# A change to a kernel

A Trainium2 kernel in raw Bass. Each change is traced through the code before it is run; then its result is given, and at the end why.

## The inputs

From the reference program:

~~~python
kernel_name = 'mk_conv_attn_hybrid_d2_conv_nhwc128_r2_56ab4b'
~~~

The reference program's inputs, by name, type and shape:

~~~text
x: float32 [2, 32, 32, 64]
L0_conv_w_qkv: float32 [64, 192]
L0_conv_b_qkv: float32 [192]
L0_conv_rpb: float32 [4, 13, 13]
L0_conv_w_proj: float32 [64, 64]
L0_conv_b_proj: float32 [64]
L1_attn_ln_weight: float32 [64]
L1_attn_ln_bias: float32 [64]
L1_ffn_ffn_w1: float32 [33, 19, 64, 256]
L1_ffn_ffn_b1: float32 [33, 19, 256]
L1_ffn_ffn_w2: float32 [33, 19, 256, 64]
L1_ffn_ffn_b2: float32 [33, 19, 64]
L1_ffn_wq: float32 [33, 19, 64, 64]
L1_ffn_wk: float32 [33, 19, 64, 64]
L1_ffn_wv: float32 [33, 19, 64, 64]
L1_ffn_wo: float32 [33, 19, 64, 64]
L1_ffn_attn_mask: bool [33, 19]
L1_ffn_ffn_mask: bool [33, 19]
~~~

## The kernel

This version passes the check below. Parts that the changes do not touch are left out, as marked.

~~~python
import concourse.bass as bass
from concourse import mybir
from concourse.alu_op_type import AluOpType as ALU
from contextlib import ExitStack
F32 = mybir.dt.float32
F32R = mybir.dt.float32r
I32 = mybir.dt.int32
U32 = mybir.dt.uint32
U8 = mybir.dt.uint8
ACT = mybir.ActivationFunctionType
AX = mybir.AxisListType
B, IMG, C = 2, 32, 64
N = IMG * IMG
NT = N // 128
NH, KW = 4, 7
HD = C // NH
RW = 2 * KW - 1
WIN = KW * IMG
OUTSIDE = 1.0e30
NB, NOPS = 33, 19
HID = 256
DEAD = 1000.0
FIRST, REST = {}, {}
# ... lines 24 to 31 left out
REC = {"w1": (0, HID), "w2": (HID, HID + 2 * C), "b1": (HID + 2 * C, HID + 2 * C + 2), "b2": (HID + 2 * C + 2, HID + 2 * C + 3)}
NREC = HID + 2 * C + 3
PAD = IMG
def laid_out(i):
# ... lines 36 to 39 left out
    def put(name, v):
        to, cols = (first, FIRST) if name in FIRST else (rest, REST)
        lo, hi = cols[name]
        to[:v.shape[0], lo:hi] = v.reshape(v.shape[0], hi - lo)
    def diagonal(w):
        w = w.reshape(C, -1, C)
        out = np.zeros((B, C, w.shape[1], B, C), np.float32)
        for b in range(B):
            out[b, :, :, b, :] = w
        return out.reshape(B * C, -1)
# ... lines 50 to 63 left out
    put("qkb", np.tile(i["L0_conv_b_qkv"][:2 * C].reshape(2, C).T, (B, 1)))
# ... lines 65 to 82 left out
def first_row(r):
    return min(max(r - KW // 2, 0), IMG - KW)
ROWS = 8
GROUPS = IMG // ROWS
LANES = ROWS * IMG
def slot(r, kr):
    return kr - r + (KW // 2 if r // ROWS < GROUPS - 1 else KW - 1)
SLOTS = max(slot(r, first_row(r) + KW - 1) for r in range(IMG)) + 1
def key_rows(g):
    for kr in range(IMG):
        qs = [q for q in range(ROWS * g, ROWS * g + ROWS) if first_row(q) <= kr < first_row(q) + KW]
        if qs:
            yield kr, qs[0], len(qs)
def build(nc, x_tok, x_chan, first, rest, rec, rpb, masks, wq, wk, wv, wo, out):
    ctx = ExitStack()
    with ctx:
        def sb(name, shape, dt=F32):
            return ctx.enter_context(nc.sbuf_tensor(name, shape, dt))
        def sem(name):
            return ctx.enter_context(nc.semaphore(name))
        sfirst = sb("sfirst", [128, FIRST["all"][1]])
        srest = sb("srest", [128, REST["all"][1]])
        def kc(name, rows=128):
            t, cols = (sfirst, FIRST) if name in FIRST else (srest, REST)
            lo, hi = cols[name]
            return t[0:rows, lo:hi]
        ident = kc("ident")
# ... lines 110 to 114 left out
        bias = sb("bias", [128, RW, IMG])
        gstat = sb("gstat", [128, 2, 6])
        gmv = sb("gmv", [128, 2])
        gtmp = sb("gtmp", [128, 6])
        qbm = sb("qbm", [128, B * NH])
        gnT = sb("gnT", [128, N])
        kT = sb("kT", [128, N])
# ... lines 122 to 133 left out
        t1 = sb("t1", [128, NT, B, C])
        cen = sb("cen", [128, NT, B, C])
        minus_half = sb("minus_half", [128, 1])
        bst = sb("bst", [128, NT * B, 6])
        mv = sb("mv", [128, NT * B, 2])
        sd = sb("sd", [128, 2, NT * B])
        rstd = sb("rstd", [128, NT * B])
        rs = sb("rs", [128, 4, NT * B])
        xh = sb("xh", [128, B, N], F32R)
        xl = sb("xl", [128, B, N], F32R)
        xa = sb("xa", [128, B, N], F32R)
        sim1 = sb("sim1", [128, NT * N])
        rsum = sb("rsum", [128, B * NT])
        rinv = sb("rinv", [128, B * NT])
# ... lines 148 to 167 left out
        dia = vbd[:, 0:NT, :, :].rearrange("p t b c -> p t (b c)")
# ... lines 169 to 172 left out
        t2 = flatp[:, 0:N].rearrange("p (t b c) -> p t b c", **tokens)
# ... lines 174 to 180 left out
        H = att[:, :]
        xn2 = sim1[:, 0:2 * NT * B * C].rearrange("p (t b w) -> p t b w", t=NT, b=B)
# ... lines 183 to 185 left out
        PS = ctx.enter_context(nc.psum_tensor("PS", [128, 8 * 512], F32))
        def bank(i, n=1):
            return PS[:, 512 * i:512 * (i + n)]
# ... lines 189 to 193 left out
        pe_nT, pe_sim, pe_rB, pe_u, pe_y = sem("pe_nT"), sem("pe_sim"), sem("pe_rB"), sem("pe_u"), sem("pe_y")
        pe_hT, pe_row, pe_z, pe_h, pe_oT = sem("pe_hT"), sem("pe_row"), sem("pe_z"), sem("pe_h"), sem("pe_oT")
        pe_aqkv, pe_asc, pe_atr, pe_ao, pe_ay = sem("pe_aqkv"), sem("pe_asc"), sem("pe_atr"), sem("pe_ao"), sem("pe_ay")
        chain, dve_zero, dve_rs = sem("chain"), sem("dve_zero"), sem("dve_rs")
# ... lines 198 to 201 left out
        dve_ve0, dve_ve1, dve_xn, dve_xa, dve_dia, dve_r, dve_xc, dve_y, dve_h0 = (
            sem("dve_ve0"), sem("dve_ve1"), sem("dve_xn"), sem("dve_xa"), sem("dve_dia"), sem("dve_r"), sem("dve_xc"),
            sem("dve_y"), sem("dve_h0"))
        h_ready, decided, w_live, dve_z, dve_o = sem("h_ready"), sem("decided"), sem("w_live"), sem("dve_z"), sem("dve_o")
        dve_aqkv, dve_amx, dve_apn, dve_apt, dve_ao = (sem("dve_aqkv"), sem("dve_amx"), sem("dve_apn"), sem("dve_apt"),
                                                       sem("dve_ao"))
        act_sd, act_q, act_k, act_p, act_rb = sem("act_sd"), sem("act_q"), sem("act_k"), sem("act_p"), sem("act_rb")
        act_sqrt, act_xh, act_e, act_f, act_us = (sem("act_sqrt"), sem("act_xh"), sem("act_e"),
                                                          sem("act_f"), sem("act_us"))
        act_z, act_ap = sem("act_z"), sem("act_ap")
        pool_xb, pool_d, pool_xn, pool_t1b, pool_t2, pool_h0 = sem("pool_xb"), sem("pool_d"), sem("pool_xn"), sem("pool_t1b"), sem("pool_t2"), sem("pool_h0")
        pool_links, act_v = sem("pool_links"), sem("act_v")
        aw_v = [w.rearrange("s o c d -> (s o) c d") for w in (wq, wk, wv, wo)]
        NQ = 2
        HALF = N // NQ
        def pending(eng, reg):
            k = eng.snap(reg, min_val=0, max_val=4 * NB - 1)
            return k
        def hold(eng, s, value):
            eng.wait_ge(s, value)
            eng.sem_inc(held, 1)
        block = ctx.enter_context(nc.Block())
        @block.sync
        def _(sp):
            sp.dma_start(xchan[:, :], x_chan).then_inc(d_x, 16)
            sp.dma_start(sfirst[:, :], first).then_inc(d_first, 16)
            for h in range(NH):
                src = bass.AP(rpb.tensor, rpb.offset + h * (RW * RW + 2 * PAD) + PAD + (KW - 1) - (IMG - 1),
                              [[1, IMG], [RW, RW], [1, IMG]])
                sp.dma_start(rawbias[IMG * h:IMG * h + IMG, :, :], src).then_inc(d_rpb, 16)
            sp.dma_start(srest[:, :], rest).then_inc(d_rest, 16)
            sp.dma_start(xtok[:, :, :, :], x_tok).then_inc(d_xtok, 16)
            sp.dma_start(m8[:, :, :], masks).then_inc(d_mask, 16)
            n = sp.alloc_register("sp_n")
            nf = sp.alloc_register("sp_nf")
            na = sp.alloc_register("sp_na")
            for r in (n, nf, na):
                sp.reg_mov(r, 0)
            key = sp.alloc_register("sp_key")
            sp.wait_ge(decided, 1)
            sp.reg_load(key, ctl[0:1, 0:1])
            with sp.While(lambda: sp.snap(key) < 4 * NB):
                k = pending(sp, key)
                op = sp.value_load(ix8[0:1, 0:1], min_val=0, max_val=NOPS - 1)
                row = sp.snap((k // 4) * NOPS + op, min_val=0, max_val=NB * NOPS - 1)
                with sp.If(k % 2 == 1):
                    sp.wait_ge(pe_ay, sp.snap(na) * NQ + 1)
                    for i in range(4):
                        for b in range(B):
                            sp.dma_start(aw[C * b:C * b + C, i, b, :],
                                         aw_v[i][bass.ds(row, 1), :, :].rearrange("u c d -> (u c) d")).then_inc(d_aw, 16)
                    sp.reg_add(na, na, 1)
                with sp.If((k // 2) % 2 == 1):
                    sp.wait_ge(w_live, sp.snap(nf) + 1)
                    sp.dma_start(stage[:, :], rec[bass.ds(row, 1), :, :].rearrange("u p w -> (u p) w")).then_inc(d_w, 16)
                    sp.reg_add(nf, nf, 1)
                sp.reg_add(n, n, 1)
                hold(sp, decided, sp.snap(n) + 1)
                sp.reg_load(key, ctl[0:1, 0:1])
            for j in range(NQ):
                sp.wait_ge(dve_o, j + 1)
                sp.dma_start(out[:, 4 * j:4 * j + 4, :, :], cen[:, 4 * j:4 * j + 4, :, :]).then_inc(d_out, 16)
            sp.wait_ge(d_out, 16 * NQ)
        @block.gpsimd
        def _(pool):
            made = [0]
            def then(ins):
                made[0] += 1
                ins.then_inc(pool_links, 1)
                pool.wait_ge(pool_links, made[0])
            nc.gpsimd.memset(qbd[C:2 * C, :, 0, :, :], 0.0).then_inc(zeroed, 1)
            pool.wait_ge(zeroed, 1)
            nc.gpsimd.memset(vbd[:, :, :, :], 0.0).then_inc(zeroed, 1)
            pool.wait_ge(zeroed, 2)
            nc.gpsimd.memset(w1z[:, :, :], 0.0)
            nc.gpsimd.memset(aw[:, :, :, :], 0.0)
# ... lines 278 to 280 left out
            pool.sem_inc(zeroed, 1)
            pool.wait_ge(d_xtok, 16)
            pool.wait_ge(dve_brow, 1)
            nc.gpsimd.tensor_tensor(xtok[:, :, :, :].rearrange("p t b c -> p (t b) c"),
                                    xtok[:, :, :, :].rearrange("p t b c -> p (t b) c"),
                                    brow[:, :].unsqueeze(1).broadcast_to([128, NT * B, C]), ALU.add).then_inc(pool_xb, 1)
            def diagonals(g):
                pool.wait_ge(dve_ri, g + 1)
                if g >= 2:
                    pool.wait_ge(pe_rb, g - 1)
                for b in range(B):
                    ins = nc.gpsimd.tensor_tensor(
                        dinv[:, g % 2, b, :, :],
                        kc("eye32").unsqueeze(1).broadcast_to([128, ROWS, IMG]),
                        prinv[:, ROWS * g:ROWS * g + ROWS, b].unsqueeze(2).broadcast_to([128, ROWS, IMG]), ALU.mult)
                ins.then_inc(pool_d, 1)
            def norm1(g):
                cols = slice(4 * g, 4 * g + 4)
                pool.wait_ge(dve_rs, g + 1)
                then(nc.gpsimd.tensor_tensor(rs[:, 2:4, cols], rs[:, 0:2, cols],
                                             minus_half[:, 0:1].unsqueeze(2).broadcast_to([128, 2, 4]), ALU.pow))
                wide = [128, 4, C]
                flat = "p t b c -> p (t b) c"
                then(nc.gpsimd.tensor_tensor(cen[:, 2 * g:2 * g + 2, :, :].rearrange(flat), t1[:, 2 * g:2 * g + 2, :, :].rearrange(flat),
                                             mv[:, cols, 0].unsqueeze(2).broadcast_to(wide), ALU.subtract))
                nc.gpsimd.tensor_tensor(a[:, 2 * g:2 * g + 2, :, :].rearrange(flat), cen[:, 2 * g:2 * g + 2, :, :].rearrange(flat),
                                        rs[:, 2, cols].unsqueeze(2).broadcast_to(wide), ALU.mult)
                twice = [128, 4, 2, C]
                nc.gpsimd.tensor_tensor(xn2[:, 2 * g:2 * g + 2, :, :].rearrange("p t b (k c) -> p (t b) k c", k=2),
                                        cen[:, 2 * g:2 * g + 2, :, :].rearrange(flat).unsqueeze(2).broadcast_to(twice),
                                        rs[:, 3, cols].unsqueeze(2).unsqueeze(3).broadcast_to(twice), ALU.mult)
                pool.drain()
                pool.sem_inc(pool_xn, 1)
            diagonals(0)
# ... lines 315 to 321 left out
            nc.gpsimd.tensor_tensor(t1b[:, :, :, :].rearrange("p t b c -> p (t b) c"), t1[:, :, :, :].rearrange("p t b c -> p (t b) c"),
                                    kc("lnb").unsqueeze(1).broadcast_to([128, NT * B, C]), ALU.add).then_inc(pool_t1b, 1)
            wide = [128, NT // 2, C]
            def half(j):
                return slice(4 * j, 4 * j + 4), slice(4 * B * j, 4 * B * j + 4 * B, B)
            def inverse_root(n, cols):
                pool.wait_ge(dve_ve0, n)
                then(nc.gpsimd.tensor_tensor(rstd[:, cols], sd[:, 0, cols], minus_half[:, 0:1].broadcast_to([128, NT // 2]), ALU.pow))
            for j in range(NQ):
# ... lines 331 to 335 left out
                then(nc.gpsimd.tensor_tensor(of, of, kc("lnw").unsqueeze(1).broadcast_to(wide), ALU.mult))
                nc.gpsimd.tensor_tensor(t2[:, t, 0, :], of, t1b[:, t, 0, :], ALU.add).then_inc(pool_t2, 1)
            for j in range(NQ):
                t, cols = half(j)
                inverse_root(NQ + j + 1, cols)
                pool.wait_ge(pool_t2, j + 1)
                of = y[:, t, 0, :]
                then(nc.gpsimd.tensor_tensor(of, t2[:, t, 0, :], mv[:, cols, 0].unsqueeze(2).broadcast_to(wide), ALU.subtract))
                nc.gpsimd.tensor_tensor(xn[:, t, 0, :], of, rstd[:, cols].unsqueeze(2).broadcast_to(wide), ALU.mult).then_inc(pool_h0, 1)
        @block.tensor
        def _(pe):
# ... lines 347 to 349 left out
            nc.tensor.matmul(bank(2)[:, 0:1], kc("pairavg"), gmv[:, 0:1], start=True, stop=True).then_inc(pe_avg, 1)
            pe.wait_ge(dve_avg, 2)
            nc.tensor.matmul(bank(2)[:, 1:2], kc("pairavg"), gtmp[:, 1:2], start=True, stop=True).then_inc(pe_avg, 1)
# ... lines 353 to 359 left out
            def values(r):
                for h in range(NH):
                    ins = nc.tensor.matmul(bank(0, 2)[IMG * h:IMG * h + IMG, IMG * r:IMG * r + IMG],
                                           gnT[:, IMG * r:IMG * r + IMG],
                                           wqkv[:, 2, :].rearrange("p (b c) -> p b c", b=B)[:, :, HD * h:HD * h + HD],
                                           start=True, stop=True)
                if r % 16 == 15:
                    ins.then_inc(pe_v, 1)
            RING = (2, 3, 7)
            def scores(r):
                if r >= len(RING):
                    pe.wait_ge(dve_s, B * (r - len(RING) + 1))
                elif r == 2:
                    pe.wait_ge(act_k, 2)
                for b in range(B):
                    ins = nc.tensor.matmul(bank(RING[r % 3])[:, 256 * b:256 * b + WIN],
                                           qbd[:, r, b, :, :].rearrange("p h w -> p (h w)"),
                                           kT[:, IMG * first_row(r):IMG * first_row(r) + WIN],
                                           start=True, stop=True)
                ins.then_inc(pe_s, 1)
            def norms(g):
                pe.wait_ge(pool_d, g + 1)
                if g >= 1:
                    pe.wait_ge(dve_t1, g)
                    pe.wait_ge(act_rb, g)
                for b in range(B):
                    ins = nc.tensor.matmul(bank(6)[C * b:C * b + C, 0:LANES], kc("vmask")[:, 0:C],
                                           dinv[:, g % 2, b, :, :].rearrange("p r w -> p (r w)"), start=True, stop=True)
                ins.then_inc(pe_rb, 1)
            def weighted(g):
                pieces = list(key_rows(g))
                flat = probT[:, g % 2, :, :, :].rearrange("p r b w -> p (r b w)")
                for n, (kr, q, nq) in enumerate(pieces):
                    q0 = q - ROWS * g
                    for b in range(B):
                        base = (q0 * B + b) * SLOTS * IMG + slot(q, kr) * IMG
                        rhs = bass.AP(flat.tensor, flat.offset + base, [flat.ap[0], [(B * SLOTS - 1) * IMG, nq], [1, IMG]])
                        ins = nc.tensor.matmul(bank(4 + g % 2)[C * b:C * b + C, IMG * q0:IMG * (q0 + nq)],
                                               vbd[:, kr, b, :], rhs, start=n == 0, stop=n == len(pieces) - 1,
                                               skip_group_check=True)
                    if n == len(pieces) - 1:
                        ins.then_inc(pe_pv, 1)
                    yield
            def project(g):
                pe.wait_ge(dve_att, g + 1)
                pe.wait_ge(act_rb, g + 1)
                for t in (2 * g, 2 * g + 1):
                    ins = nc.tensor.matmul(bank(6)[:, LANES + 128 * (t % 2):LANES + 128 * (t % 2) + 128],
                                           att[:, 128 * t:128 * t + 128], wpr, start=True, stop=True)
                ins.then_inc(pe_pr, 1)
            def normal_tokens(j):
                pe.wait_ge(pool_xn, 2 * j + 2)
                for b in range(B):
                    for t in range(4 * j, 4 * j + 4):
                        to = bank(b) if j == 0 else bank(7 - b)
                        ins = nc.tensor.transpose(to[:, 128 * (t % 4):128 * (t % 4) + 128], xn2[:, t, b, :], ident)
                    ins.then_inc(pe_nT, 1)
            pe.wait_ge(d_rest, 16)
            nc.tensor.matmul(bank(3)[:, 0:C], kc("vb", C).broadcast_to([C, 128]), wpr[0:C, 0:C],
                             start=True, stop=True).then_inc(pe_vb, 1)
            for r in range(IMG // 2):
                values(r)
# ... lines 422 to 426 left out
            for r in range(IMG):
# ... lines 428 to 439 left out
                if rg == 3 and g >= 1:
                    for _ in work:
                        pass
                    pe.wait_ge(dve_t, 4 * g)
                    pe.wait_ge(act_v, min(g, 2))
                    if g == 1:
                        pe.wait_ge(act_q, 2)
# ... lines 447 to 455 left out
            for _ in work:
                pass
            project(GROUPS - 2)
            pe.wait_ge(dve_t, 4 * GROUPS)
            for _ in weighted(GROUPS - 1):
                pass
            norms(GROUPS - 1)
            normal_tokens(0)
            project(GROUPS - 1)
            pe.wait_ge(dve_t1, GROUPS)
            normal_tokens(1)
            def similarities(b, m):
                i = NT * b + m
                if m == 0:
                    pe.wait_ge(dve_xa, B + b + 1)
                if i >= 2:
                    pe.wait_ge(act_e, i - 1)
                for part, lhs in enumerate((xh, xl)):
                    for j in range(NQ):
                        ins = nc.tensor.matmul(bank(2 + 2 * (i % 2) + j), lhs[:, b, 128 * m:128 * m + 128],
                                               xa[:, b, HALF * j:HALF * j + HALF], start=part == 0, stop=part == 1)
                ins.then_inc(pe_sim, 1)
            def row_norms(b):
                pe.wait_ge(dve_dia, b + 1)
                if b == 1:
                    pe.wait_ge(act_e, B * NT)
                for j in range(NQ):
                    ins = nc.tensor.matmul(bank(2 * b + j), kc("ones"), dia[:, 4 * j:4 * j + 4, :].rearrange("p t n -> p (t n)"),
                                           start=True, stop=True)
                ins.then_inc(pe_rB, 1)
            def gathered(b, m, halves):
                i = NT * b + m
                pe.wait_ge(dve_r, i + 1)
                pe.wait_ge(act_f, i + 1)
                pe.wait_ge(dve_xc, i + 1)
                for j in halves:
                    cols = slice(HALF * j, HALF * j + HALF)
                    row, col = (rr[:, m % 4, cols], ff[:, m % 4, cols]) if b == 0 else (
                        sim1[:, N * m + HALF * j:N * m + HALF * j + HALF], big[:, N * m + HALF * j:N * m + HALF * j + HALF])
                    to = bank(6 - 2 * b + j)
                    nc.tensor.matmul(to[0:C, :], a[:, m, b, :], row, start=m == 0, stop=m == NT - 1)
                    ins = nc.tensor.matmul(to[C:2 * C, :], xc[:, b, m, :], col, start=m == 0, stop=m == NT - 1)
                if b == 0 or m == NT - 1:
                    ins.then_inc(pe_u, 1)
            def to_tokens(b, j, to):
                pe.wait_ge(act_us, NQ * b + j + 1)
                for t in range(4 * j, 4 * j + 4):
                    ins = nc.tensor.matmul(to[:, C * t:C * t + C], us[:, b, 128 * t:128 * t + 128], kc("fold"),
                                           start=True, stop=True)
                ins.then_inc(pe_y, 1)
            for m in range(NT):
                similarities(0, m)
            for m in range(4):
                similarities(1, m)
            row_norms(0)
            pe.wait_ge(dve_xa, 2 * B)
            for m in range(NT):
                if m == 0:
                    similarities(1, 4)
                if m < 3:
                    similarities(1, m + 5)
                gathered(0, m, range(NQ))
                if m == 4:
                    row_norms(1)
            pe.wait_ge(dve_r, NT)
            order = [(0, 0), (0, 1), (1, 0), (0, 2), (0, 3), (1, 1), (0, 4), (0, 5), (1, 2), (0, 6), (0, 7)]
            for j, m in order:
                gathered(1, m, (j,))
                if (j, m) == (0, 1):
                    for half in range(NQ):
                        to_tokens(0, half, bank(0))
            for m in range(3, NT):
# ... lines 528 to 538 left out
            def decide_row(count):
                pe.wait_ge(h_ready, count)
                nc.tensor.transpose(bank(1)[0:1, 0:C], H[0:C, 0:1], ident[0:C, 0:C]).then_inc(pe_row, 1)
            n, nf, na, hv = (pe.alloc_register(f"pe_{s}") for s in ("n", "nf", "na", "hv"))
            for r in (n, nf, na):
# ... lines 544 to 548 left out
            with pe.While(lambda: pe.snap(key) < 4 * NB):
# ... lines 550 to 591 left out
                with pe.If((k // 2) % 2 == 1):
# ... lines 593 to 595 left out
                    for j in range(NQ):
                        pe.wait_ge(h_ready, have + (j - 1))
                        for b in range(B):
                            for mc in range(2):
                                nc.tensor.matmul(bank(4 * j + 2 * b + mc), w1z[:, b, 128 * mc:128 * mc + 128],
                                                 H[:, HALF * j:HALF * j + HALF], start=True, stop=True).then_inc(pe_z, 1)
                            if (j, b) == (1, 0):
                                hold(pe, h_ready, have + 1)
                                decide_row(1)
                        pe.wait_ge(act_z, done * 6 + 4 * j + 2)
                        if j == 0:
                            pe.wait_ge(dve_z, done * 2 + 2)
# ... lines 608 to 624 left out
        @block.scalar
        def _(act):
            act.wait_ge(d_first, 16)
            nc.scalar.activation(gtmp[:, 5:6], kc("pairavg")[:, 0:1], ACT.Sqrt)
            act.wait_ge(dve_var, 1)
            nc.scalar.activation(gtmp[:, 3:4], gtmp[:, 2:3], ACT.Sqrt).then_inc(act_sd, 1)
            act.wait_ge(dve_qb, 1)
            def queries(j, h):
                rows = slice(IMG // 2 * j, IMG // 2 * (j + 1))
                ins = nc.scalar.activation(qbd[0:C, rows, 0, h, :], bank(4 + j)[0:C, :].rearrange("p (r w) -> p r w", w=IMG),
                                           ACT.Identity, scale=kc("qmask", C)[:, h:h + 1], bias=qbm[0:C, h:h + 1])
                if h == NH - 1:
                    ins.then_inc(act_q, 1)
            def values(c, h):
                if h == 0:
                    act.wait_ge(pe_v, c + 1)
                if (c, h) == (0, 0):
                    act.wait_ge(zeroed, 2)
                part = slice(IMG * h, IMG * h + IMG)
                ins = nc.scalar.activation(vbd[part, 16 * c:16 * c + 16, :, HD * h:HD * h + HD],
                                           bank(c)[part, :].rearrange("p (r b d) -> p r b d", b=B, d=HD), ACT.Copy)
                if h == NH - 1:
                    ins.then_inc(act_v, 1)
            def divisors(g):
                act.wait_ge(pe_rb, g + 1)
                if g >= 2:
                    act.wait_ge(dve_att, g - 1)
                nc.scalar.activation(rbs[:, g % 2, :], bank(6)[:, 0:LANES], ACT.Copy).then_inc(act_rb, 1)
            def high(n):
                act.wait_ge(pe_nT, n + 1)
                j, b = n // B, n % B
                nc.scalar.activation(xh[:, b, HALF * j:HALF * j + HALF], bank(b) if j == 0 else bank(7 - b),
                                     ACT.Copy).then_inc(act_xh, 1)
            act.wait_ge(pe_q, 1)
            for h in range(NH):
                queries(0, h)
# ... lines 661 to 680 left out
            for b in range(B):
                high(b)
            divisors(GROUPS - 1)
            for b in range(B):
                high(B + b)
            def expsim(b, m):
                i = NT * b + m
                act.wait_ge(pe_sim, i + 1)
                nc.scalar.activation(sims[b][:, N * m:N * m + N], bank(2 + 2 * (i % 2), 2), ACT.Exp, scale=2.0,
                                     accum_out=rsum[:, i:i + 1]).then_inc(act_e, 1)
            def expcol(b, m):
                i = NT * b + m
                act.wait_ge(dve_r, i + 1)
                if b == 0:
                    if m >= 4:
                        act.wait_ge(pe_u, m - 3)
                    to, of = ff[:, m % 4, :], rr[:, m % 4, :]
                else:
                    to, of = big[:, N * m:N * m + N], sim1[:, N * m:N * m + N]
                nc.scalar.activation(to, of, ACT.Exp, accum_out=csum[:, i:i + 1]).then_inc(act_f, 1)
            def take_sums(b, j):
                act.wait_ge(pe_u, NT if b == 0 else NT + j + 1)
                nc.scalar.activation(us[:, b, HALF * j:HALF * j + HALF], bank(6 - 2 * b + j), ACT.Copy).then_inc(act_us, 1)
            def root(n, j):
                act.wait_ge(dve_ve1, n + 1)
                cols = slice(4 * B * j + 1, 4 * B * j + 4 * B, B)
                nc.scalar.activation(sd[:, 1, cols], sd[:, 0, cols], ACT.Sqrt).then_inc(act_sqrt, 1)
            for m in range(NT):
                expsim(0, m)
            for m in range(4):
                expsim(1, m)
            for m in range(NT):
                expcol(0, m)
                if m < 4:
                    expsim(1, m + 4)
            for m in range(NT):
                expcol(1, m)
                if m == 0:
                    for j in range(NQ):
                        take_sums(0, j)
            nc.scalar.activation(gtmp[:, 5:6], kc("ones")[:, 0:1], ACT.Sqrt)
            take_sums(1, 0)
            root(0, 0)
            take_sums(1, 1)
# ... lines 725 to 733 left out
            with act.While(lambda: act.snap(key) < 4 * NB):
                k = pending(act, key)
                with act.If(k % 2 == 1):
                    done = act.snap(na)
                    for u in range(B * NT):
                        act.wait_ge(dve_amx, done * (B * NT) + u + 1)
                        nc.scalar.activation(ap_, bank(0, 2), ACT.Exp, scale=C ** -0.5, bias=am_stat[:, 1:2],
                                             accum_out=am_stat[:, 2:3]).then_inc(act_ap, 1)
                    act.reg_add(na, na, 1)
                with act.If((k // 2) % 2 == 1):
                    done = act.snap(nf)
                    act.wait_ge(w_live, done + 2)
                    for j in range(NQ):
                        for b, mc in ((0, 0), (0, 1), (1, 0), (1, 1))[:2 * j + 2]:
                            act.wait_ge(pe_z, done * 8 + 4 * j + 2 * b + mc + 1)
                            nc.scalar.activation(z[:, j, b, mc, :], bank(4 * j + 2 * b + mc), ACT.Relu,
                                                 bias=b1l[:, mc:mc + 1]).then_inc(act_z, 1)
                    act.reg_add(nf, nf, 1)
                act.reg_add(n, n, 1)
# ... lines 753 to 755 left out
        def _(dve):
            links = [0]
            def link(ins):
                links[0] += 1
                ins.then_inc(chain, 1)
                dve.wait_ge(chain, links[0])
# ... lines 762 to 788 left out
            def queries(j, h):
                rows = slice(IMG // 2 * j, IMG // 2 * (j + 1))
                if h == 0:
                    dve.wait_ge(pe_q, j + 1)
                ins = v.tensor_scalar(qbd[C:2 * C, rows, 1, h, :],
                                      bank(4 + j)[C:2 * C, :].rearrange("p (r w) -> p r w", w=IMG),
                                      qkb[C:2 * C, 0:1], kc("qmask")[C:2 * C, NH + h:NH + h + 1], ALU.add, ALU.mult)
                if h == NH - 1:
                    ins.then_inc(dve_q, 1)
# ... lines 798 to 802 left out
            def shifted_scores(i):
                r = i // B
                d = first_row(r) - r + KW - 1
                dve.wait_ge(pe_s, r + 1)
                if i >= 4:
                    dve.wait_ge(act_p, i - 3)
                v.tensor_tensor_reduce(out=sneg[:, i % 4, :],
                                       in0=bank((2, 3, 7)[r % 3])[:, 256 * (i % B):256 * (i % B) + WIN],
                                       in1=bias[:, d:d + KW, :].rearrange("p d k -> p (d k)"), scale=1.0, scalar=3.0e38,
                                       op0=ALU.add, op1=ALU.min, accum_out=nmax[:, i:i + 1]).then_inc(dve_s, 1)
# ... lines 813 to 830 left out
            def normalise(g):
                dve.wait_ge(pe_pv, g + 1)
                dve.wait_ge(act_rb, g + 1)
                v.tensor_tensor(att[:, LANES * g:LANES * g + LANES], bank(4 + g % 2)[:, 0:LANES], rbs[:, g % 2, :],
                                ALU.mult).then_inc(dve_att, 1)
            def residual(g):
                dve.wait_ge(pe_pr, g + 1)
                dve.wait_ge(pool_xb, 1)
                v.tensor_tensor(t1[:, 2 * g:2 * g + 2, :, :].rearrange("p t b c -> p (t b c)"),
                                bank(6)[:, LANES:LANES + 2 * 128],
                                xtok[:, 2 * g:2 * g + 2, :, :].rearrange("p t b c -> p (t b c)"), ALU.add).then_inc(dve_t1, 1)
            def token_stats(src, cols):
                for t, b in cols:
                    ins = v.bn_stats(bst[:, B * t + b, :], src[:, t, b, :])
                link(ins)
                for t, b in cols:
                    ins = v.bn_aggr(mv[:, B * t + b, :], bst[:, B * t + b, :])
                link(ins)
            def norm1_stats(g):
                dve.wait_ge(dve_t1, g + 1)
                token_stats(t1, [(t, b) for t in (2 * g, 2 * g + 1) for b in range(B)])
                cols = slice(4 * g, 4 * g + 4)
                link(v.tensor_scalar(rs[:, 0, cols], mv[:, cols, 1], 1e-5, None, ALU.add))
                link(v.tensor_scalar(rs[:, 1, cols], rs[:, 0, cols], 1e-24, None, ALU.mult))
                v.scalar_tensor_tensor(rs[:, 1, cols], mv[:, cols, 1], float(C), rs[:, 1, cols], ALU.mult, ALU.max)
                dve.drain()
                dve.sem_inc(dve_rs, 1)
            def low(n):
                j, b = n // B, n % B
                dve.wait_ge(act_xh, n + 1)
                src, cols = bank(b) if j == 0 else bank(7 - b), slice(HALF * j, HALF * j + HALF)
                link(v.tensor_tensor(xl[:, b, cols], src, xh[:, b, cols].bitcast(F32), ALU.subtract))
                v.tensor_copy(xa[0:C, b, cols], xh[0:C, b, cols].bitcast(F32))
                v.tensor_copy(xa[C:2 * C, b, cols], xl[C:2 * C, b, cols].bitcast(F32)).then_inc(dve_xa, 1)
            for i in range(B * IMG):
                shifted_scores(i)
# ... lines 867 to 884 left out
            normalise(GROUPS - 1)
            residual(GROUPS - 1)
            norm1_stats(GROUPS - 1)
            for b in range(B):
                low(B + b)
            dve.wait_ge(d_mask, 16)
            dve.wait_ge(zeroed, 3)
# ... lines 892 to 894 left out
            link(v.tensor_tensor(mf[0:1, 0, :], mf[0:1, 0, :], mf[0:1, 1, :], ALU.add))
            link(v.tensor_tensor(code[:, :].rearrange("u (o s) -> u s o", s=NB), mf[0:1, 0, :].rearrange("u (s o) -> u s o", o=NOPS),
                                 kc("step4", 1).unsqueeze(2).broadcast_to([1, NB, NOPS]), ALU.add))
            def inverse_sums(b):
                dve.wait_ge(act_e, NT * (b + 1))
                if b:
                    dve.wait_ge(pe_rB, b)
                link(v.reciprocal(rinv[:, NT * b:NT * b + NT], rsum[:, NT * b:NT * b + NT]))
                v.tensor_tensor(dia[:, :, :], ident.unsqueeze(1).broadcast_to([128, NT, 128]),
                                rinv[:, NT * b:NT * b + NT].unsqueeze(2).broadcast_to([128, NT, 128]),
                                ALU.mult).then_inc(dve_dia, 1)
            def rows(b, m):
                if b == 0 and m >= 4:
                    dve.wait_ge(pe_u, m - 3)
                of = sims[b][:, N * m:N * m + N]
                v.tensor_tensor(rr[:, m % 4, :] if b == 0 else of, of, bank(2 * b, 2), ALU.mult).then_inc(dve_r, 1)
            def columns(b, m):
                i = NT * b + m
                dve.wait_ge(act_f, i + 1)
                link(v.reciprocal(cinv[:, i:i + 1], csum[:, i:i + 1]))
                v.tensor_scalar(xc[:, b, m, :], a[:, m, b, :], cinv[:, i:i + 1], None, ALU.mult).then_inc(dve_xc, 1)
            inverse_sums(0)
            dve.wait_ge(pool_xn, GROUPS)
            dve.wait_ge(pe_rB, 1)
            for m in range(NT):
                rows(0, m)
                if m:
                    columns(0, m - 1)
                if m == 5:
                    inverse_sums(1)
            columns(0, NT - 1)
            def keep(b, tiles, of):
                n = len(tiles)
                t = slice(tiles[0], tiles[0] + n)
                link(v.scalar_tensor_tensor(y[:, t, b, :], of[:, C * t.start:C * t.stop].rearrange("p (t c) -> p t c", c=C), -0.1,
                                            a[:, t, b, :], ALU.mult, ALU.add))
            def variances(src, b, tiles, eps, signal):
                token_stats(src, [(t, b) for t in tiles])
                cols = slice(B * tiles[0] + b, B * tiles[-1] + b + 1, B)
                v.tensor_scalar(sd[:, 0, cols], mv[:, cols, 1], eps, None, ALU.add).then_inc(signal, 1)
            def half(j):
                return range(4 * j, 4 * j + 4)
            dve.wait_ge(pe_rB, 2)
            for m in range(NT):
                rows(1, m)
                if m:
                    columns(1, m - 1)
                if m in (3, 4):
                    dve.wait_ge(pe_y, NQ)
                    keep(0, half(m - 3), bank(0))
                    variances(y, 0, half(m - 3), 1e-6, dve_ve0)
                if m in (6, 7):
                    dve.wait_ge(pool_t2, m - 5)
                    variances(t2, 0, half(m - 6), 1e-5, dve_ve0)
            columns(1, NT - 1)
            def normed(j, of, n):
                tiles = half(j)
                cols = slice(4 * B * j + 1, 4 * B * j + 4 * B, B)
                dve.wait_ge(pe_y, NQ + j + 1)
                keep(1, tiles, of)
                variances(y, 1, tiles, 1e-6, dve_ve1)
                dve.wait_ge(act_sqrt, n)
                link(v.reciprocal(rstd[:, cols], sd[:, 1, cols]))
                for t in tiles:
                    ins = v.scalar_tensor_tensor(y[:, t, 1, :], y[:, t, 1, :], mv[:, B * t + 1, 0:1], kc("lnw"), ALU.subtract, ALU.mult)
                link(ins)
                for t in tiles:
                    ins = v.scalar_tensor_tensor(t2[:, t, 1, :], y[:, t, 1, :], rstd[:, B * t + 1:B * t + 2], t1b[:, t, 1, :],
                                                 ALU.mult, ALU.add)
                link(ins)
                variances(t2, 1, tiles, 1e-5, dve_ve1)
                dve.wait_ge(act_sqrt, n + 1)
                link(v.reciprocal(rstd[:, cols], sd[:, 1, cols]))
                for t in tiles:
                    ins = v.tensor_scalar(xn[:, t, 1, :], t2[:, t, 1, :], mv[:, B * t + 1, 0:1], rstd[:, B * t + 1:B * t + 2],
                                          ALU.subtract, ALU.mult)
                ins.then_inc(dve_h0, 1)
# ... lines 972 to 1054 left out
def kernel(**inputs):
# ... lines 1056 to 1061 left out
    for name, v in laid_out({k: _np.asarray(v) for k, v in inputs.items()}).items():
        v = _np.ascontiguousarray(v)
        arrays[f"in_{name}_dram"] = v
        args.append(nc.dram_tensor(f"in_{name}_dram", v.shape, _mybir.dt.from_np(v.dtype), kind="ExternalInput").ap())
    args.append(nc.dram_tensor("out_dram", (128, NT, B, C), F32, kind="ExternalOutput").ap())
# ... lines 1067 to 1070 left out
~~~

## The check

Each version is built for the chip and then run in the instruction-level simulator with its race detector on. The run must end, and the outputs must be finite and agree with the reference within bounds. A version can fail by a data race, a semaphore race, a deadlock, NaN or inf, wrong values, a read of memory that it has not written, or a refusal by the build. The simulator fills memory that was never written with NaN and refuses most reads of bytes that still belong to an earlier tile. The race detector takes semaphore waits and drains, with what follows from them, as order. Queue order serves between TensorE's matmuls and transposes, except in the row-tile case below; on another engine it does not order a compute instruction's write after an earlier compute instruction's read, whatever the distance. It also counts as data races, when nothing orders them, two engines on one PSUM bank and 32-partition quadrant, reads included; two matmuls from different row tiles of one tiling mode into one bank and quadrant; and two Pool instructions in which different Q7 cores both read or both write the same 16 partitions, the cores being counted from each operand's start partition. A wait on an engine's compute instruction covers its earlier compute instructions. Most reads of SBUF or PSUM bytes last written under another tensor's name are refused, padding included.

## Change 1, to the kernel above

~~~diff
--- before.py
+++ after.py
@@ -206,9 +206,9 @@
         dve_aqkv, dve_amx, dve_apn, dve_apt, dve_ao = (sem("dve_aqkv"), sem("dve_amx"), sem("dve_apn"), sem("dve_apt"),
                                                        sem("dve_ao"))
         act_sd, act_q, act_k, act_p, act_rb = sem("act_sd"), sem("act_q"), sem("act_k"), sem("act_p"), sem("act_rb")
-        act_sqrt, act_xh, act_e, act_f, act_us = (sem("act_sqrt"), sem("act_xh"), sem("act_e"),
+        act_sqrt, act_xh, act_xa, act_e, act_f, act_us = (sem("act_sqrt"), sem("act_xh"), sem("act_xa"), sem("act_e"),
                                                           sem("act_f"), sem("act_us"))
-        act_z, act_ap = sem("act_z"), sem("act_ap")
+        act_z, act_ap, act_root = sem("act_z"), sem("act_ap"), sem("act_root")
         pool_xb, pool_d, pool_xn, pool_t1b, pool_t2, pool_h0 = sem("pool_xb"), sem("pool_d"), sem("pool_xn"), sem("pool_t1b"), sem("pool_t2"), sem("pool_h0")
         pool_links, act_v = sem("pool_links"), sem("act_v")
         aw_v = [w.rearrange("s o c d -> (s o) c d") for w in (wq, wk, wv, wo)]
@@ -296,19 +296,24 @@
                 ins.then_inc(pool_d, 1)
             def norm1(g):
                 cols = slice(4 * g, 4 * g + 4)
+                last = g == GROUPS - 1
                 pool.wait_ge(dve_rs, g + 1)
-                then(nc.gpsimd.tensor_tensor(rs[:, 2:4, cols], rs[:, 0:2, cols],
-                                             minus_half[:, 0:1].unsqueeze(2).broadcast_to([128, 2, 4]), ALU.pow))
+                if not last:
+                    then(nc.gpsimd.tensor_tensor(rs[:, 2:4, cols], rs[:, 0:2, cols],
+                                                 minus_half[:, 0:1].unsqueeze(2).broadcast_to([128, 2, 4]), ALU.pow))
+                else:
+                    pool.wait_ge(dve_xn, 1)
                 wide = [128, 4, C]
                 flat = "p t b c -> p (t b) c"
                 then(nc.gpsimd.tensor_tensor(cen[:, 2 * g:2 * g + 2, :, :].rearrange(flat), t1[:, 2 * g:2 * g + 2, :, :].rearrange(flat),
                                              mv[:, cols, 0].unsqueeze(2).broadcast_to(wide), ALU.subtract))
                 nc.gpsimd.tensor_tensor(a[:, 2 * g:2 * g + 2, :, :].rearrange(flat), cen[:, 2 * g:2 * g + 2, :, :].rearrange(flat),
                                         rs[:, 2, cols].unsqueeze(2).broadcast_to(wide), ALU.mult)
-                twice = [128, 4, 2, C]
-                nc.gpsimd.tensor_tensor(xn2[:, 2 * g:2 * g + 2, :, :].rearrange("p t b (k c) -> p (t b) k c", k=2),
-                                        cen[:, 2 * g:2 * g + 2, :, :].rearrange(flat).unsqueeze(2).broadcast_to(twice),
-                                        rs[:, 3, cols].unsqueeze(2).unsqueeze(3).broadcast_to(twice), ALU.mult)
+                if not last:
+                    twice = [128, 4, 2, C]
+                    nc.gpsimd.tensor_tensor(xn2[:, 2 * g:2 * g + 2, :, :].rearrange("p t b (k c) -> p (t b) k c", k=2),
+                                            cen[:, 2 * g:2 * g + 2, :, :].rearrange(flat).unsqueeze(2).broadcast_to(twice),
+                                            rs[:, 3, cols].unsqueeze(2).unsqueeze(3).broadcast_to(twice), ALU.mult)
                 pool.drain()
                 pool.sem_inc(pool_xn, 1)
             diagonals(0)
@@ -408,7 +413,11 @@
                                            att[:, 128 * t:128 * t + 128], wpr, start=True, stop=True)
                 ins.then_inc(pe_pr, 1)
             def normal_tokens(j):
-                pe.wait_ge(pool_xn, 2 * j + 2)
+                if j == 0:
+                    pe.wait_ge(pool_xn, 2)
+                else:
+                    pe.wait_ge(pool_xn, 3)
+                    pe.wait_ge(dve_xn, 1)
                 for b in range(B):
                     for t in range(4 * j, 4 * j + 4):
                         to = bank(b) if j == 0 else bank(7 - b)
@@ -456,11 +465,12 @@
             for _ in work:
                 pass
             project(GROUPS - 2)
+            pe.wait_ge(act_v, 2)
+            normal_tokens(0)
             pe.wait_ge(dve_t, 4 * GROUPS)
-            for _ in weighted(GROUPS - 1):
-                pass
-            norms(GROUPS - 1)
-            normal_tokens(0)
+            for n, _ in enumerate(weighted(GROUPS - 1)):
+                if n == 6:
+                    norms(GROUPS - 1)
             project(GROUPS - 1)
             pe.wait_ge(dve_t1, GROUPS)
             normal_tokens(1)
@@ -468,6 +478,7 @@
                 i = NT * b + m
                 if m == 0:
                     pe.wait_ge(dve_xa, B + b + 1)
+                    pe.wait_ge(act_xa, B + b + 1)
                 if i >= 2:
                     pe.wait_ge(act_e, i - 1)
                 for part, lhs in enumerate((xh, xl)):
@@ -475,14 +486,12 @@
                         ins = nc.tensor.matmul(bank(2 + 2 * (i % 2) + j), lhs[:, b, 128 * m:128 * m + 128],
                                                xa[:, b, HALF * j:HALF * j + HALF], start=part == 0, stop=part == 1)
                 ins.then_inc(pe_sim, 1)
-            def row_norms(b):
-                pe.wait_ge(dve_dia, b + 1)
+            def row_norms(b, j):
+                pe.wait_ge(dve_dia, NQ * b + j + 1)
                 if b == 1:
                     pe.wait_ge(act_e, B * NT)
-                for j in range(NQ):
-                    ins = nc.tensor.matmul(bank(2 * b + j), kc("ones"), dia[:, 4 * j:4 * j + 4, :].rearrange("p t n -> p (t n)"),
-                                           start=True, stop=True)
-                ins.then_inc(pe_rB, 1)
+                nc.tensor.matmul(bank(2 * b + j), kc("ones"), dia[:, 4 * j:4 * j + 4, :].rearrange("p t n -> p (t n)"),
+                                 start=True, stop=True).then_inc(pe_rB, 1)
             def gathered(b, m, halves):
                 i = NT * b + m
                 pe.wait_ge(dve_r, i + 1)
@@ -505,23 +514,25 @@
                 ins.then_inc(pe_y, 1)
             for m in range(NT):
                 similarities(0, m)
-            for m in range(4):
+            pe.wait_ge(dve_xa, 2 * B)
+            row_norms(0, 0)
+            for m in range(3):
                 similarities(1, m)
-            row_norms(0)
-            pe.wait_ge(dve_xa, 2 * B)
+            row_norms(0, 1)
             for m in range(NT):
                 if m == 0:
-                    similarities(1, 4)
-                if m < 3:
-                    similarities(1, m + 5)
+                    similarities(1, 3)
+                if m < 4:
+                    similarities(1, m + 4)
                 gathered(0, m, range(NQ))
                 if m == 4:
-                    row_norms(1)
+                    for j in range(NQ):
+                        row_norms(1, j)
             pe.wait_ge(dve_r, NT)
             order = [(0, 0), (0, 1), (1, 0), (0, 2), (0, 3), (1, 1), (0, 4), (0, 5), (1, 2), (0, 6), (0, 7)]
             for j, m in order:
                 gathered(1, m, (j,))
-                if (j, m) == (0, 1):
+                if (j, m) == (0, 3):
                     for half in range(NQ):
                         to_tokens(0, half, bank(0))
             for m in range(3, NT):
@@ -653,8 +664,9 @@
             def high(n):
                 act.wait_ge(pe_nT, n + 1)
                 j, b = n // B, n % B
-                nc.scalar.activation(xh[:, b, HALF * j:HALF * j + HALF], bank(b) if j == 0 else bank(7 - b),
-                                     ACT.Copy).then_inc(act_xh, 1)
+                of, cols = bank(b) if j == 0 else bank(7 - b), slice(HALF * j, HALF * j + HALF)
+                nc.scalar.activation(xh[:, b, cols], of, ACT.Copy).then_inc(act_xh, 1)
+                nc.scalar.activation(xa[0:C, b, cols], of[0:C, :], ACT.Copy).then_inc(act_xa, 1)
             act.wait_ge(pe_q, 1)
             for h in range(NH):
                 queries(0, h)
@@ -681,6 +693,12 @@
             for b in range(B):
                 high(b)
             divisors(GROUPS - 1)
+            table = nc.scalar.activation
+            table(gtmp[:, 5:6], kc("ones")[:, 0:1], ACT.Sqrt)
+            act.wait_ge(dve_rs, GROUPS)
+            cols = slice(NT * B - 4, NT * B)
+            nc.scalar.activation(rs[:, 2:4, cols], rs[:, 0:2, cols], ACT.Sqrt).then_inc(act_root, 1)
+            table(gtmp[:, 5:6], kc("ones")[:, 0:1], ACT.Exp)
             for b in range(B):
                 high(B + b)
             def expsim(b, m):
@@ -707,15 +725,15 @@
                 nc.scalar.activation(sd[:, 1, cols], sd[:, 0, cols], ACT.Sqrt).then_inc(act_sqrt, 1)
             for m in range(NT):
                 expsim(0, m)
-            for m in range(4):
+            for m in range(3):
                 expsim(1, m)
             for m in range(NT):
                 expcol(0, m)
-                if m < 4:
-                    expsim(1, m + 4)
+                if m < 5:
+                    expsim(1, m + 3)
             for m in range(NT):
                 expcol(1, m)
-                if m == 0:
+                if m == 2:
                     for j in range(NQ):
                         take_sums(0, j)
             nc.scalar.activation(gtmp[:, 5:6], kc("ones")[:, 0:1], ACT.Sqrt)
@@ -860,7 +878,6 @@
                 dve.wait_ge(act_xh, n + 1)
                 src, cols = bank(b) if j == 0 else bank(7 - b), slice(HALF * j, HALF * j + HALF)
                 link(v.tensor_tensor(xl[:, b, cols], src, xh[:, b, cols].bitcast(F32), ALU.subtract))
-                v.tensor_copy(xa[0:C, b, cols], xh[0:C, b, cols].bitcast(F32))
                 v.tensor_copy(xa[C:2 * C, b, cols], xl[C:2 * C, b, cols].bitcast(F32)).then_inc(dve_xa, 1)
             for i in range(B * IMG):
                 shifted_scores(i)
@@ -885,6 +902,16 @@
             normalise(GROUPS - 1)
             residual(GROUPS - 1)
             norm1_stats(GROUPS - 1)
+            last = slice(NT * B - 4, NT * B)
+            dve.wait_ge(act_root, 1)
+            link(v.reciprocal(rs[:, 2:4, last], rs[:, 2:4, last]))
+            for t in (NT - 2, NT - 1):
+                for b in range(B):
+                    k = B * t + b
+                    ins = v.tensor_scalar(xn2[:, t, b, :].rearrange("p (k c) -> p k c", k=2),
+                                          t1[:, t, b, :].unsqueeze(1).broadcast_to([128, 2, C]),
+                                          mv[:, k, 0:1], rs[:, 3, k:k + 1], ALU.subtract, ALU.mult)
+            ins.then_inc(dve_xn, 1)
             for b in range(B):
                 low(B + b)
             dve.wait_ge(d_mask, 16)
@@ -895,14 +922,14 @@
             link(v.tensor_tensor(mf[0:1, 0, :], mf[0:1, 0, :], mf[0:1, 1, :], ALU.add))
             link(v.tensor_tensor(code[:, :].rearrange("u (o s) -> u s o", s=NB), mf[0:1, 0, :].rearrange("u (s o) -> u s o", o=NOPS),
                                  kc("step4", 1).unsqueeze(2).broadcast_to([1, NB, NOPS]), ALU.add))
-            def inverse_sums(b):
-                dve.wait_ge(act_e, NT * (b + 1))
+            def inverse_sums(b, j):
+                dve.wait_ge(act_e, NT * b + 4 * j + 4)
                 if b:
-                    dve.wait_ge(pe_rB, b)
-                link(v.reciprocal(rinv[:, NT * b:NT * b + NT], rsum[:, NT * b:NT * b + NT]))
-                v.tensor_tensor(dia[:, :, :], ident.unsqueeze(1).broadcast_to([128, NT, 128]),
-                                rinv[:, NT * b:NT * b + NT].unsqueeze(2).broadcast_to([128, NT, 128]),
-                                ALU.mult).then_inc(dve_dia, 1)
+                    dve.wait_ge(pe_rB, NQ * b)
+                at = slice(NT * b + 4 * j, NT * b + 4 * j + 4)
+                link(v.reciprocal(rinv[:, at], rsum[:, at]))
+                v.tensor_tensor(dia[:, 4 * j:4 * j + 4, :], ident.unsqueeze(1).broadcast_to([128, 4, 128]),
+                                rinv[:, at].unsqueeze(2).broadcast_to([128, 4, 128]), ALU.mult).then_inc(dve_dia, 1)
             def rows(b, m):
                 if b == 0 and m >= 4:
                     dve.wait_ge(pe_u, m - 3)
@@ -913,15 +940,17 @@
                 dve.wait_ge(act_f, i + 1)
                 link(v.reciprocal(cinv[:, i:i + 1], csum[:, i:i + 1]))
                 v.tensor_scalar(xc[:, b, m, :], a[:, m, b, :], cinv[:, i:i + 1], None, ALU.mult).then_inc(dve_xc, 1)
-            inverse_sums(0)
+            for j in range(NQ):
+                inverse_sums(0, j)
             dve.wait_ge(pool_xn, GROUPS)
-            dve.wait_ge(pe_rB, 1)
+            dve.wait_ge(pe_rB, NQ)
             for m in range(NT):
                 rows(0, m)
                 if m:
                     columns(0, m - 1)
                 if m == 5:
-                    inverse_sums(1)
+                    for j in range(NQ):
+                        inverse_sums(1, j)
             columns(0, NT - 1)
             def keep(b, tiles, of):
                 n = len(tiles)
@@ -934,19 +963,19 @@
                 v.tensor_scalar(sd[:, 0, cols], mv[:, cols, 1], eps, None, ALU.add).then_inc(signal, 1)
             def half(j):
                 return range(4 * j, 4 * j + 4)
-            dve.wait_ge(pe_rB, 2)
+            dve.wait_ge(pe_rB, 2 * NQ)
             for m in range(NT):
                 rows(1, m)
                 if m:
                     columns(1, m - 1)
-                if m in (3, 4):
+                if m in (4, 5):
                     dve.wait_ge(pe_y, NQ)
-                    keep(0, half(m - 3), bank(0))
-                    variances(y, 0, half(m - 3), 1e-6, dve_ve0)
-                if m in (6, 7):
-                    dve.wait_ge(pool_t2, m - 5)
-                    variances(t2, 0, half(m - 6), 1e-5, dve_ve0)
+                    keep(0, half(m - 4), bank(0))
+                    variances(y, 0, half(m - 4), 1e-6, dve_ve0)
             columns(1, NT - 1)
+            for j in range(NQ):
+                dve.wait_ge(pool_t2, j + 1)
+                variances(t2, 0, half(j), 1e-5, dve_ve0)
             def normed(j, of, n):
                 tiles = half(j)
                 cols = slice(4 * B * j + 1, 4 * B * j + 4 * B, B)
~~~

### Trace

1. The hunks, in order.
- New semaphores `act_xa`, `act_root`.
- Pool `norm1`: for g = 3 the `pow` and the `xn2` write go, and a wait on `dve_xn` comes.
- PE `normal_tokens(1)` waits `pool_xn` 3 and `dve_xn` 1.
- PE: `normal_tokens(0)` (banks 0, 1) moves ahead of `weighted(3)`, and `norms(3)` (bank 6) moves inside it.
- `similarities` gains an `act_xa` wait. `row_norms(b, j)` is split, so `pe_rB` counts to 4.
- PE order: `row_norms(0, 0)` comes earlier, and `to_tokens(0, ·)` moves to (0, 3).
- ACT `high` also copies the bank to `xa[0:C]`.
- ACT: Sqrt into `rs[:, 2:4, 12:16]`, between two dummy writes of `gtmp[:, 5:6]`.
- ACT: `expsim` is reordered, and `take_sums(0, ·)` moves to m == 2.
- DVE `low` loses the `xa[0:C]` copy.
- DVE: reciprocal of `rs`, then `xn2` tiles 6 and 7, then `dve_xn`.
- `inverse_sums(b, j)` is split, with new `pe_rB` counts.
- `keep` and `variances` move.

Constants: NT = 8, GROUPS = 4, NQ = 2, HALF = 512, C = 64.

2. `high(0)` against `low(0)`, bank 0. ACT issues two instructions:
`activation(xh[:, b, cols], of, ACT.Copy).then_inc(act_xh, 1)`, then
`activation(xa[0:C, b, cols], of[0:C, :], ACT.Copy).then_inc(act_xa, 1)`.
The second reads bank 0 on partitions 0-63, quadrants 0 and 1. `low(n)` has one wait, `dve.wait_ge(act_xh, n + 1)`, and then `v.tensor_tensor(xl[:, b, cols], src, ...)` reads `src = bank(0)` on all 128 partitions. Is the second ACT read ordered against this DVE read? `act_xh` = 1 comes from the first instruction and covers only earlier ACT work. The only `act_xa` wait in the diff is the PE's in `similarities`. ACT waits on nothing between its two copies, so neither read precedes the other. The Trainium skill, "PSUM — Partial Sum Buffer", states that two engines on one bank and quadrant collide, a ScalarE read against a VectorE read included, and the check counts the same. The calls `low(0)` and `low(1)` lie in left-out lines, and no guess is made about waits around them.

3. The same for the printed calls `high(B + b)` and `low(B + b)`. For n = 2, j = 1 and b = 0, both use `bank(7)`, with `act_xh` ≥ 3. For n = 3 both use `bank(6)`, with `act_xh` ≥ 4. Could an earlier DVE wait cover the `xa` copy of `high(2)`? The last ACT wait before `low(2)` is `dve.wait_ge(act_root, 1)`, and the Sqrt that raises it comes before `high(2)` in ACT order, so it does not. In the other direction, `high(3)` waits only on `pe_nT` ≥ 4. For n = 2, the `act_xh` ≥ 4 wait of `low(3)` covers the copy only after `low(2)` has read. ACT and DVE therefore read bank 7, quadrants 0-1, with no order, and the same holds on bank 6. This conflict exists on every schedule.

4. The two dummy activations. `table(gtmp[:, 5:6], ..., ACT.Sqrt)` and `table(gtmp[:, 5:6], ..., ACT.Exp)` write the same bytes on one engine. Between them stand `act.wait_ge(dve_rs, GROUPS)` and the real Sqrt. `dve_rs` = 4 follows `residual(3)`, which follows `pe_pr` 4, which follows `act_rb` 4 from `divisors(3)`. That instruction precedes the first dummy, so the wait does not cover it. The check states queue order for TensorE only, so a write-after-write report is possible here. It would also be a data race.

5. The g = 3 normalisation chain. `rs[:, 0:2, 12:16]` is written in `norm1_stats(3)` before `dve.drain()` and `dve_rs` = 4. ACT takes the Sqrt after that wait. DVE inverts after `act_root` 1 under `link`, which gives x^-0.5 as `pow` did. `xn2[:, t, b, :]` has width 128, viewed as [128, 2, 64], and k = 12..15 matches `cols`. (t1 − mean)·rs[3] is the removed Pool formula. Pool reads `rs[:, 2, cols]` after `dve_xn` 1, which covers the reciprocal. The removed Pool `xn2` write carried no wait of its own. The loop reuses the name `k` at DVE top level, and `b` is rebound by the next loop. `dve_xn` is declared in the passing code. Any increment of it in left-out lines cannot be seen. The values hold.

6. The moved `normal_tokens(0)`. Banks 0-1 hold the `values` output, read by ACT up to `act_v` = 2, and `pe.wait_ge(act_v, 2)` closes that. `pool_xn` ≥ 2 needs `norm1(1)`, and so `project(1)`, which is already issued before `project(GROUPS - 2)`. The Pool call order is left out. `key_rows(3)` covers kr 21..31, 11 pieces with 2 yields fewer than 22 matmuls per piece pair, one yield each, so n == 6 is reached. `norms(3)` writes bank 6 inside a group on bank 5, so the written-bits of bank 5 are untouched. It waits `dve_t1` 3 and `act_rb` 3 for the earlier readers of bank 6.

7. The phrase on yields in step 6 is put plainly: 11 pieces, 2 matmuls and one yield each, n = 0..10. `normal_tokens(1)` writes banks 7 and 6 after `dve_t1` 4, while `project(3)` waited `act_rb` 4. Its tiles 4-5 come from `pool_xn` 3 and tiles 6-7 from `dve_xn` 1, so all four have writers.

8. `row_norms(0, j)` into banks 0-1. The readers were `high(0..1)` and `low(0..1)`. `similarities(0, 0)` waits `dve_xa` 3 and `act_xa` 3, which cover them. `dve_dia` 1 needs `act_e` 4, which is reachable. `dve_dia` 2 needs `act_e` 8, and `expsim(0, 7)` needs only `pe_sim` 8. `inverse_sums(1, j)` rewrites `dia` after `pe_rB` 2, when both reads are done. `rows(0, ·)` waits 2 and `rows(1, ·)` waits 4, the new totals.

9. Cycles in the similarity phase. `similarities(1, 3)` needs `act_e` 10 and `similarities(1, 4)` needs 11, both given by the three leading `expsim(1, ·)`. `gathered(0, 0)` needs `act_f` 1. `similarities(1, 5)` needs 12, from `expsim(1, 3)` after `expcol(0, 0)`. `similarities(1, 7)` needs 14, after `expcol(0, 2)`. `row_norms(1, 0)` at m = 4 needs `dve_dia` 3, and so `act_e` 12 and 16. `rows(0, 5)` needs `pe_u` 2. `expsim(1, 7)` follows `expcol(0, 4)`, which needs `pe_u` 1. All are met, with no loop. `gathered(0, 0)` writes banks 6-7 after `dve_xa` 4 and, through `similarities(1, 0)`, `act_xa` 4.

10. The tail. `to_tokens(0, ·)` follows `gathered(1, 3, (0,))`, which needs `dve_xc` 12 from `columns(1, 3)` at m = 4. DVE issues that before `dve.wait_ge(pe_y, NQ)`. `act_us` 2 comes after `expcol(1, 2)`, ahead of `expcol(1, 3)`. Bank 0 is freed by `dve_r` 8. `dve_ve0` keeps its order: y, y, t2, t2. No stall follows.

11. Weighing. The counts, values and cycles close. The ACT read `of[0:C, :]` and the DVE read of `src` share a bank and quadrants with only `act_xh` between them, which is certain from the printed lines for banks 7 and 6 and likely earlier on bank 0. The `gtmp` overwrite is a possible second fault of the same kind. The forecast is a data race, a PSUM bank conflict between ScalarE and VectorE.

Verdict before the run: it fails with a data race (chance of passing: 4 in 100).

### Result

The version failed with a data race.

~~~text
PsumBankConflict: PSUM bank conflict (core 0): DVE READ(PS) and the earlier Activation READ(PS) both use PSUM bank 0, partitions 0-31, and nothing orders them: the earlier instruction is Activation instruction #89 and engine DVE is only synchronized with Activation instructions through #88.
Prior Instruction I-1655 : ACT Activation out=[dt.float32r@xa_set:[[2048, 64], [1, 512]]] in=[dt.float32@PS_set:[[4096, 64], [1, 512]], 0, 1, 0] func=ActivationFunctionType.Copy  update:S[act_xa]++1
Current Instruction I-2244 : DVE TensorTensor wait:S[act_xh]>=1 out=[dt.float32r@xl_set:[[2048, 128], [1, 512]]] in=[dt.float32@PS_set:[[4096, 128], [1, 512]], dt.float32@xh_set:[[2048, 128], [1, 512]]] op=AluOpType.subtract  update:S[chain]++1
~~~

## Trying a fix

Step 2 found this: I-1655 is the `xa[0:C]` copy of `high(0)`, Activation #89, and I-2244 the subtract of `low(0)`, whose `act_xh` >= 1 reaches only #88. Waiting on `act_xa` reaches both copies and mends step 3's banks 7 and 6. Step 4's unordered `gtmp` rewrite gets an `act_root` wait.

~~~diff
--- before.py
+++ after.py
@@ -699,4 +699,5 @@
             cols = slice(NT * B - 4, NT * B)
             nc.scalar.activation(rs[:, 2:4, cols], rs[:, 0:2, cols], ACT.Sqrt).then_inc(act_root, 1)
+            act.wait_ge(act_root, 1)
             table(gtmp[:, 5:6], kc("ones")[:, 0:1], ACT.Exp)
             for b in range(B):
@@ -876,5 +877,5 @@
             def low(n):
                 j, b = n // B, n % B
-                dve.wait_ge(act_xh, n + 1)
+                dve.wait_ge(act_xa, n + 1)
                 src, cols = bank(b) if j == 0 else bank(7 - b), slice(HALF * j, HALF * j + HALF)
                 link(v.tensor_tensor(xl[:, b, cols], src, xh[:, b, cols].bitcast(F32), ALU.subtract))
~~~

`act_xa` rises once per `high(n)`, after both bank reads, so `low(n)` starts behind them and `xh` is covered too. `high(n)` waits only on `pe_nT`, so no cycle arises. The real Sqrt raises `act_root`, and waiting for it covers the first dummy write. No count changes. The remaining risk is a second fault hidden behind this one, such as a storage alias in left-out lines that the later Pool work for g = 3 or the moved PE and DVE work meets. Chance of passing: 81 in 100.

The patched version passed the check.

The run confirms that the patched version passes the check; it was not run on a chip. It cures the bank fault, since `low(n)` now reads after both ScalarE reads, and gives up the overlap of the `xa[0:C]` copy with the subtract of `low(n)`. The change's split of the copies stays. `act_xh` has no printed waiter left. The `act_root` wait was not tested alone, so its need is not proven.

## Why change 1 failed

The rule comes from the Trainium skill, "PSUM — Partial Sum Buffer": two engines on one bank and quadrant at the same time collide, reads against reads included. In the passing kernel the `xh` copy was the only ScalarE read of the bank in `high`, so the `act_xh` wait covered it, and DVE filled `xa[0:C]` from SBUF.

By the same page, a chip on which the two reads overlap raises `PSUM_COLLISION` with status 1004 and returns mostly wrong data to the readers (not run).

The trace in hindsight. Step 2 decided it. It left waits around the unprinted `low(0)` call open; the message shows that none covers #89.

Step 6 garbled its count ("2 yields fewer than 22 matmuls per piece pair"). Step 7 corrected it: 11 pieces, 22 matmuls, 11 yields.

Step 9 says `row_norms(1, 0)` needs "`dve_dia` 3, and so `act_e` 12 and 16". `dve_dia` 3 needs only 12; the 16 comes from the PE's own `pe.wait_ge(act_e, B * NT)`.

Steps 5 and 6 rested on left-out lines (`dve_xn`, Pool call order). The first run stopped before step 3's banks 7 and 6; the patched version covers them too. Step 4's `gtmp[:, 5:6]` overwrite was not reached either, and the patched version orders it, so no run shows whether it would have been reported.

To carry over. When a PSUM read or write is added on one engine after the instruction that raises a semaphore, check every other engine that waits on that semaphore and then touches the same bank and quadrant. That wait does not cover the later instruction, and two reads that overlap collide as well.
